# A change to a kernel

A Trainium2 kernel in Tile for eight cores. Each change is traced through the code before it is run; then its result is given, and at the end why.

## The reference

~~~python
import numpy as np
import jax
import jax.numpy as jnp
def _softmax(x, axis=-1):
    return jax.nn.softmax(x, axis=axis)
def _gelu(x):
    return jax.nn.gelu(x, approximate=True)
def _silu(x):
    return jax.nn.silu(x)
def _sigmoid(x):
    return jax.nn.sigmoid(x)
def _layernorm(x, axis=-1, eps=1e-5):
    m = jnp.mean(x, axis=axis, keepdims=True)
    v = jnp.var(x, axis=axis, keepdims=True)
    return (x - m) / jnp.sqrt(v + eps)
def _scatter_add(tgt, idx, src, axis=0):
    return tgt.at[idx].add(src)
def _segment_sum(src, seg, n):
    return jax.ops.segment_sum(src, seg, n)
kernel_name = 'mk_rec_standalone_d1_rec_40f637'
def setup_float32(seed: int = 0):
    np.random.seed(seed)
    _w = jnp.asarray
    def _rec_inputs():
        import jax
        import jax.numpy as jnp
        _rk = jax.random.key(0)
        r_x = 7.22013e-05 + 1.00017 * jax.random.normal(jax.random.fold_in(_rk, 1), (4096, 512), jnp.float32)
        return r_x
    r_x = _rec_inputs()
    def _L0_rec_setup():
        import jax, jax.numpy as jnp
        import numpy as np
        IN, H1, H2, H3, H4, OUT = (512, 2048, 2048, 1024, 512, 1)
        key = jax.random.key(0)
        ks = jax.random.split(key, 12)
        def lin(k, fan_in, fan_out):
            bound = 1.0 / np.sqrt(fan_in)
            k1, k2 = jax.random.split(k)
            W = jax.random.uniform(k1, (fan_out, fan_in), jnp.float32, -bound, bound)
            b = jax.random.uniform(k2, (fan_out,), jnp.float32, -bound, bound)
            return (W, b)
        x = jax.random.normal(ks[0], (16384, IN), jnp.float32)
        cross_w = jnp.ones((IN,), jnp.float32)
        cross_b = jnp.zeros((IN,), jnp.float32)
        W1, b1 = lin(ks[1], IN, H1)
        W2, b2 = lin(ks[2], H1, H2)
        W3, b3 = lin(ks[3], H2, H3)
        W4, b4 = lin(ks[4], H3, H4)
        Wo, bo = lin(ks[5], H4, OUT)
        return {'x': x, 'cross_w': cross_w, 'cross_b': cross_b, 'W1': W1, 'b1': b1, 'W2': W2, 'b2': b2, 'W3': W3, 'b3': b3, 'W4': W4, 'b4': b4, 'Wo': Wo, 'bo': bo}
    _L0_rec_all = _L0_rec_setup()
    _L0_rec_in = {k: v for k, v in _L0_rec_all.items() if k in ('cross_w', 'cross_b', 'W1', 'b1', 'W2', 'b2', 'W3', 'b3', 'W4', 'b4', 'Wo', 'bo', )}
    del _L0_rec_all
    return {
        "r_x": r_x,
        "L0_rec_cross_w": _L0_rec_in["cross_w"],
        "L0_rec_cross_b": _L0_rec_in["cross_b"],
        "L0_rec_W1": _L0_rec_in["W1"],
        "L0_rec_b1": _L0_rec_in["b1"],
        "L0_rec_W2": _L0_rec_in["W2"],
        "L0_rec_b2": _L0_rec_in["b2"],
        "L0_rec_W3": _L0_rec_in["W3"],
        "L0_rec_b3": _L0_rec_in["b3"],
        "L0_rec_W4": _L0_rec_in["W4"],
        "L0_rec_b4": _L0_rec_in["b4"],
        "L0_rec_Wo": _L0_rec_in["Wo"],
        "L0_rec_bo": _L0_rec_in["bo"],
    }
def reference_float32(r_x, L0_rec_cross_w, L0_rec_cross_b, L0_rec_W1, L0_rec_b1, L0_rec_W2, L0_rec_b2, L0_rec_W3, L0_rec_b3, L0_rec_W4, L0_rec_b4, L0_rec_Wo, L0_rec_bo):
    import jax
    import jax.numpy as jnp
    def _L0_rec_ref(x, cross_w, cross_b, W1, b1, W2, b2, W3, b3, W4, b4, Wo, bo):
        import jax, jax.numpy as jnp
        import numpy as np
        IN, H1, H2, H3, H4, OUT = (512, 2048, 2048, 1024, 512, 1)
        xw = x @ cross_w
        h = x * xw[:, None] + cross_b + x
        h = jax.nn.relu(h @ W1.T + b1)
        h = jax.nn.relu(h @ W2.T + b2)
        h = jax.nn.relu(h @ W3.T + b3)
        h = jax.nn.relu(h @ W4.T + b4)
        return h @ Wo.T + bo
    y = _L0_rec_ref(r_x, L0_rec_cross_w, L0_rec_cross_b, L0_rec_W1, L0_rec_b1, L0_rec_W2, L0_rec_b2, L0_rec_W3, L0_rec_b3, L0_rec_W4, L0_rec_b4, L0_rec_Wo, L0_rec_bo)
    return y
_drawn_inputs = setup_float32
def setup_float32(seed=0):
    import zlib
    import numpy as np
    out = dict(_drawn_inputs(seed))
    spreads = {'L0_rec_cross_w': (1.0, 0.2), 'L0_rec_cross_b': (0.0, 0.8)}
    factors = {'L0_rec_b1': 27.041, 'L0_rec_b2': 8.0, 'L0_rec_b3': 8.0, 'L0_rec_b4': 4.327}
    for name, (base, spread) in spreads.items():
        noise = np.random.default_rng([zlib.crc32(name.encode()), seed]).standard_normal(out[name].shape)
        drawn = base * np.exp(spread * noise) if base else spread * noise
        out[name] = jnp.asarray(drawn.astype(out[name].dtype))
    for name, factor in factors.items():
        out[name] = (out[name] * factor).astype(out[name].dtype)
    return out
def setup_inputs():
    return {k: jnp.asarray(v).astype(jnp.bfloat16) for k, v in setup_float32(0).items()}
def reference(**inputs):
    out = reference_float32(**{k: v.astype(jnp.float32) for k, v in inputs.items()})
    return jax.tree.map(lambda v: v.astype(jnp.bfloat16), out)
~~~

## The kernel

This version passes the check below. Lines that stand in the diff are not repeated here, as marked.

~~~python
from concourse import mybir
BF = mybir.dt.bfloat16
F32 = mybir.dt.float32
ACT = mybir.ActivationFunctionType
ALU = mybir.AluOpType
ET = mybir.EngineType
P = 128
T = 512
H = 256
def input_shard_spec():
    return {"r_x": (("core_a", "core_b", "hbm"), None)}
def kernel(tc, ins, outs):
    nc = tc.nc
    out = outs[0]
    x = ins["r_x"]
    W1, W2, W3, W4 = [ins["L0_rec_W%d" % i] for i in (1, 2, 3, 4)]
    with (
        tc.sbuf_pool(name="const", bufs=1) as cp,
# ... lines 19 to 25 stand in the diff
        tc.sbuf_pool(name="scl", bufs=4) as hp,
        tc.psum_pool(name="ps", bufs=8) as pp,
        tc.manual_schedule(),
    ):
        def bank(dtype=F32, n=T, p=P):
            return pp.tile([p, n], dtype, name="ps", tag="ps")
        def shared(tag):
            return (lp if tag == "left" else ip).tile([P, 5 * T], BF, name=tag, tag=tag)
        def four(t, o, n):
            return t[:, o : o + 4 * n].rearrange("p (k n) -> p k n", k=4)
        t = shared("right")
        xT = [four(t, s * 4 * H, H) for s in (0, 1)]
        w1 = []
        wlow = rp.tile([P, 8 * T], BF, name="wlow", tag="raw")
        def load_w1(r, n):
            t = four(shared("left"), 0, n) if n == T else four(wlow, 4 * r, n)
            nc.sync.dma_start_transpose(out=t, in_=W1[r : r + n, :])
            for m in range(n // P):
                w1.append(t[:, :, m * P : (m + 1) * P])
        nc.sync.dma_start_transpose(out=xT[0][:], in_=x[0:H, :])
        load_w1(0, 256)
        nc.sync.dma_start_transpose(out=xT[1][:], in_=x[H:T, :])
        load_w1(256, 256)
        load_w1(512, 256)
        load_w1(768, 256)
        load_w1(1024, 512)
        load_w1(1536, 512)
        raws = []
        for Wl, pairs in ((W2, 8), (W3, 4)):
            for i in range(pairs):
                t = rp.tile([P, 16, 2 * P], BF, name="raw", tag="raw")
                nc.sync.dma_start_transpose(out=t[:], in_=Wl[i * 256 : (i + 1) * 256, :])
                raws.append(t)
        w4 = rp.tile([P, 8, T], BF, name="w4", tag="raw")
        nc.sync.dma_start_transpose(out=w4[:], in_=W4[:, :])
        crow = cp.tile([8, P], BF, name="crow")
        nc.gpsimd.dma_start(out=crow[0:4, :], in_=ins["L0_rec_cross_w"][:].rearrange("(k p) -> k p", p=P))
        nc.gpsimd.dma_start(out=crow[4:8, :], in_=ins["L0_rec_cross_b"][:].rearrange("(k p) -> k p", p=P))
        ident = cp.tile([64, 64], BF, name="ident")
        nc.gpsimd.memset(ident[:], 1.0)
        nc.gpsimd.affine_select(
            out=ident[:], in_=ident[:], compare_op=ALU.is_equal, fill=0.0, base=0,
            pattern=[[-1, 64]], channel_multiplier=1,
        )
        prow = cp.tile([64, P], BF, name="prow")
        off = {}
        r = 0
        for n in ("b1", "b2", "b3", "b4", "Wo"):
            v = ins["L0_rec_" + n]
            src = v[:, :].flatten() if n == "Wo" else v[:]
            k = src.shape[0] // P
            nc.gpsimd.dma_start(out=prow[r : r + k, :], in_=src.rearrange("(k p) -> k p", p=P))
            off[n] = r
            r += k
        npar = r
        bo = cp.tile([1, 1], BF, name="bo")
        nc.gpsimd.dma_start(out=bo[:], in_=ins["L0_rec_bo"][:].unsqueeze(1))
        z = cp.tile([P, T], BF, name="z")
        nc.vector.memset(z[:], 0.0)
        warm = bank()
        for _ in range(6):
            nc.tensor.matmul(warm[:], lhsT=z[:, 0:P], rhs=z[:], start=True, stop=True)
        zf = cp.tile([P, 1], F32, name="zf")
        nc.scalar.activation(zf[:], z[:, 0:1], ACT.Relu)
        cps = bank(BF, 8)
        nc.tensor.transpose(cps[:], crow[:], ident[0:8, 0:8])
        cwb = cp.tile([P, 8], BF, name="cwb")
        nc.vector.tensor_copy(cwb[:], cps[:])
        cbb = cwb[:, 4:8]
        nc.tensor.matmul(warm[:, 0:H], lhsT=z[:, 0:P], rhs=z[:, 0:H], start=True, stop=True)
        cbf = cp.tile([P, 4], F32, name="cbf")
        nc.vector.tensor_copy(cbf[:], cps[:, 4:8])
        xw1 = ip.tile([P, 5 * T // 2], F32, name="right", tag="right")[:, 0:T].rearrange("p (s t) -> p s t", s=2)
        l1t = ip.tile([P, 5 * T // 2], F32, name="right", tag="right")
        h0t = shared("right")
        h0 = [four(h0t, s * 4 * H, H) for s in (0, 1)]
        def cross(s):
            xw = bank()
            for k in range(4):
                nc.tensor.matmul(xw[:, 0:H], lhsT=cwb[:, k : k + 1].to_broadcast([P, P]), rhs=xT[s][:, k, :], start=k == 0, stop=k == 3)
            return xw
        def widen(s, xw):
            nc.scalar.activation(xw1[:, s, :], xw[:, 0:H], ACT.Identity, bias=1.0)
        def scale(s, ks):
            for k in ks:
                t = hp.tile([P, H], F32, name="h0t", tag="h0t")
                nc.vector.tensor_tensor(out=t[:], in0=xw1[:, s, :], in1=xT[s][:, k, :], op=ALU.mult)
                if k:
                    nc.scalar.activation(h0[s][:, k, :], t[:], ACT.Identity, bias=cbf[:, k : k + 1])
                else:
                    nc.gpsimd.tensor_scalar(
                        out=h0[s][:, k, :], in0=t[:], scalar1=cbf[:, k : k + 1], scalar2=None, op0=ALU.add
                    )
        par = cp.tile([P, 64], F32, name="par")
        parb = cp.tile([P, 64], BF, name="parb")
        def params():
            pt = bank(BF, 64)
            nc.tensor.transpose(pt[:, :npar], prow[:npar, :], ident[:npar, :npar])
            nc.vector.tensor_copy(parb[:, :npar], pt[:, :npar])
            nc.vector.tensor_copy(par[:, :npar], pt[:, :npar])
        c1 = cp.tile([P, 2], F32, name="c1")
        def l1(j, s, rhs):
            ps = bank()
            for m in (0, 1):
                for k in range(4):
                    nc.tensor.matmul(
                        ps[:, m * H : (m + 1) * H], lhsT=w1[2 * j + m][:, k, :], rhs=rhs[s][:, k, :],
                        start=k == 0, stop=k == 3, skip_group_check=True,
                    )
            return ps
        def l1_bias():
            ps = bank(n=2)
            for m in (0, 1):
                for k in range(4):
                    nc.tensor.matmul(
                        ps[:, m : m + 1], lhsT=w1[m][:, k, :], rhs=cbb[:, k : k + 1], start=k == 0, stop=k == 3,
                        skip_group_check=True,
                    )
            return ps
        def l1_unscaled(ps, s):
            t = l1t[:, s * T : (s + 1) * T].rearrange("p (m t) -> p m t", m=2)
            nc.vector.tensor_tensor(
                out=t, in0=ps[:].rearrange("p (m t) -> p m t", m=2),
                in1=xw1[:, s : s + 1, :].to_broadcast([P, 2, H]), op=ALU.mult,
            )
            return t
        def l1_evac(src, j, s, bias):
            for m in (0, 1):
                nc.scalar.activation(
                    h1[:, 2 * j + m, s * H : (s + 1) * H], src[:, m * H : (m + 1) * H], ACT.Relu,
                    bias=bias[:, m : m + 1],
                )
        def l1_b(j):
            b = off["b1"] + 2 * j
            return par[:, b : b + 2]
        FORMS = (
            (0, 0, 1, 1, ALU.add), (1, 0, 0, 0, ALU.subtract), (0, 0, 0, 1, ALU.add), (1, 0, 1, 1, ALU.add),
# ... lines 163 to 174 stand in the diff
            def dsum_dd(self, j):
                b11, b21, b12, b22 = self.blocks(j)
                nc.vector.tensor_tensor(out=self.dd[:, j, :], in0=b11, in1=b22, op=ALU.add)
            def dsum_rest(self, j):
                b11, b21, b12, b22 = self.blocks(j)
                h, d, vec = self.h, self.d[j], nc.vector
                vec.tensor_tensor(out=d[:, 1, :], in0=b21, in1=b11, op=ALU.subtract)
                vec.tensor_tensor(out=d[:, 0, :], in0=b12, in1=b22, op=ALU.subtract)
                vec.tensor_tensor(
                    out=d[:, 2:4, :], in0=h[:, 2 * j : 2 * j + 2, 0:H], in1=h[:, 2 * j : 2 * j + 2, H:T], op=ALU.add
                )
            def dsum(self, j):
                self.dsum_dd(j)
                self.dsum_rest(j)
# ... lines 189 to 195 stand in the diff
                    (0, b[0][1], b[1][1], ALU.subtract),
                    (4, b[1][0], b[1][1], ALU.add),
# ... lines 198 to 204 stand in the diff
        dda = cp.tile([P, 8, H], BF, name="dda")
        ddb = cp.tile([P, 8, H], BF, name="ddb")
        R1.sums(da, dda)
# ... lines 208 to 240 stand in the diff
                    nc.tensor.matmul(
                        ps, lhsT=lhs[:, k, :], rhs=rhs(k), start=start and k == 0, stop=k == 3, skip_group_check=True
                    )
        def f32t(name, tag=None):
            return tp.tile([P, H], F32, name=name, tag=tag or name)
        def small(name):
            return qp.tile([P, P], F32, name=name, tag=name)
        class Pair:
            def __init__(self, ws, R, hn, i, b0):
# ... lines 250 to 256 stand in the diff
                    4: lambda k: t[:, 2 * k + 1, P : 2 * P], 5: lambda k: ws.get(2)[:, k, :],
                    6: lambda k: ws.get(1)[:, k, :], 7: lambda k: ws.get(4)[:, k, :],
                }[m]
                rhs = {
                    1: lambda k: self.R.dd[:, k, :], 2: lambda k: h[:, 2 * k, 0:H], 3: lambda k: d[k][:, 0, :],
                    4: lambda k: d[k][:, 1, :], 5: lambda k: h[:, 2 * k + 1, H:T], 6: lambda k: d[k][:, 2, :],
# ... lines 263 to 269 stand in the diff
                    )
            def out(self, r, c, src):
                nc.scalar.activation(
# ... lines 273 to 286 stand in the diff
                pa, pb, pc = bank(), bank(), bank()
# ... lines 288 to 294 stand in the diff
                self.out(1, 0, pb[:, 0:H])
                self.mul(3, pa, False)
                self.out(0, 1, pa[:, 0:H])
# ... lines 298 to 304 stand in the diff
                nc.scalar.copy(s2[:], pb[:, 0:H])
                work()
# ... lines 307 to 410 stand in the diff
        x1w = cross(1)
        p01 = l1(0, 1, xT)
        scale(0, (0, 1))
        widen(1, x1w)
        scale(0, (2, 3))
        scale(1, range(4))
        params()
        pb1 = l1_bias()
        b = off["b1"]
        nc.vector.tensor_tensor(out=c1[:], in0=pb1[:], in1=par[:, b : b + 2], op=ALU.add)
        r0 = l1_unscaled(p00, 0)
        l1_evac(r0.rearrange("p m t -> p (m t)"), 0, 0, c1)
        r1 = l1_unscaled(p01, 1)
        l1_evac(l1(1, 0, h0), 1, 0, l1_b(1))
        l1_evac(r1.rearrange("p m t -> p (m t)"), 0, 1, c1)
        l1_evac(l1(2, 0, h0), 2, 0, l1_b(2))
        R1.dsum(0)
        l1_evac(l1(1, 1, h0), 1, 1, l1_b(1))
        R1.dsum(1)
        l1_evac(l1(2, 1, h0), 2, 1, l1_b(2))
        R1.dsum(2)
# ... lines 432 to 505 stand in the diff
        def relu(o, i, m, eng):
            b = par[:, off["b4"] + m : off["b4"] + m + 1]
            if eng == 0:
                nc.scalar.activation(o, i, ACT.Relu, bias=b)
            else:
                nc.vector.tensor_scalar(out=o, in0=i, scalar1=b, scalar2=0.0, op0=ALU.add, op1=ALU.max)
        wo = off["Wo"]
        one = cp.tile([P, P], BF, name="one")
        nc.gpsimd.memset(one[:], 0.0)
        nc.gpsimd.memset(one[:, 0:1], 1.0)
        wo3 = cp.tile([P, P], BF, name="wo3")
        nc.gpsimd.memset(wo3[:], 0.0)
        nc.gpsimd.tensor_copy(wo3[:, 0:1], parb[:, wo + 3 : wo + 4])
        bof = cp.tile([1, 1], F32, name="bof")
        nc.gpsimd.tensor_copy(bof[:], bo[:])
        r4 = ip.tile([P, 5 * T // 2], F32, name="right", tag="right")[:, 0 : 2 * T].rearrange("p (m t) -> p m t", m=2)
        r42 = lp.tile([P, 5 * T // 2], F32, name="left", tag="left")
        zz = [[hp.tile([P, H], F32, name="zz%d%d" % (j, i), tag="h0t") for i in (0, 1)] for j in (0, 1)]
        z4 = cp.tile([P, T], BF, name="z4")
        l4 = bank()
        for k in (0, 1, 2, 3, 4, 5, 7, 6):
            nc.tensor.matmul(
                l4[:], lhsT=w4[:, k, 2 * P : 3 * P], rhs=h3[:, k, :], start=k == 0, stop=k == 6
            )
        def early():
            late()
            relu(r42[:, 0:T], l4[:], 2, 0)
            for half in (0, 1):
                nc.vector.tensor_scalar(
                    out=zz[0][half][:], in0=r42[:, half * H : (half + 1) * H], scalar1=par[:, wo + 2 : wo + 3],
                    scalar2=None, op0=ALU.mult,
                )
        seen = [0, 0]
        def weigh(m, half):
            sl = slice(half * H, (half + 1) * H)
            n = seen[half]
            seen[half] += 1
            nc.vector.scalar_tensor_tensor(
                out=z4[:, sl] if n else zz[1][half][:], in0=r4[:, m, sl], scalar=par[:, wo + m : wo + m + 1],
                in1=zz[n][half][:], op0=ALU.mult, op1=ALU.add,
            )
        Q = H // 2
        pieces = [slice(0, H), slice(H, H + Q), slice(H + Q, T)]
        h4 = [cp.tile([P, sl.stop - sl.start], BF, name="h4_%d" % i) for i, sl in enumerate(pieces)]
        def block3(i):
            sl = pieces[i]
            n = sl.stop - sl.start
            ps = bank()
            for k in range(8):
                nc.tensor.matmul(
                    ps[:, 0:n], lhsT=w4[:, k, 3 * P : 4 * P], rhs=h3[:, k, sl], start=k == 0, stop=k == 7
                )
            relu(h4[i][:], ps[:, 0:n], 3, i // 2)
        def mid():
# ... lines 560 to 566 stand in the diff
        block3(2)
        py = [bank() for _ in pieces]
        def out_z(i, first):
            sl = pieces[i]
            nc.tensor.matmul(
                py[i][:, 0 : sl.stop - sl.start], lhsT=one[:], rhs=z4[:, sl], start=first, stop=not first
            )
        def out_h(i, first):
            n = pieces[i].stop - pieces[i].start
            nc.tensor.matmul(py[i][:, 0:n], lhsT=wo3[:], rhs=h4[i][:], start=first, stop=not first)
        out_h(1, True)
        out_z(1, False)
        out_z(0, True)
        out_h(0, False)
        out_z(2, True)
        out_h(2, False)
        mine = cp.tile([1, T], BF, name="mine")
        for i in (1, 0, 2):
            sl = pieces[i]
            n = sl.stop - sl.start
            if i == 0:
                nc.scalar.activation(mine[:, sl], py[i][0:1, 0:n], ACT.Identity, bias=bof[:])
            else:
                nc.vector.tensor_scalar(out=mine[:, sl], in0=py[i][0:1, 0:n], scalar1=bof[:], scalar2=None, op0=ALU.add)
        every = cp.tile([1, 8, T], BF, name="every")
        with tc.collective(replica_groups=[list(range(8))], shared_outs=[every[:]], sems=1) as cc:
            (recv,) = cc.sems
            inc = cc.remote_dma_broadcast_einops(every[:], mine[:], remote_sem=recv, repeat="R p f -> S p R f")
            cc.wait_inc(recv, inc, acquire=[every[:]])
        nc.sync.dma_start(out=out[:, :].flatten().rearrange("(o t) -> o t", o=1), in_=every[:].rearrange("p r f -> p (r f)"))
~~~

## The check

Each version is built for the chip and then run in the instruction-level simulator with its race detector on. The run must end, and the outputs must be finite and agree with the reference within bounds. A version can fail by a data race, a semaphore race, a deadlock, NaN or inf, wrong values, a read of memory that it has not written, or a refusal by the build. The simulator fills memory that was never written with NaN and refuses most reads of bytes that still belong to an earlier tile. Tile gives a tile its slot at its first write; tiles of one tag take their slots in the order in which the code first writes them, while other ready work may be reordered; a deadlock over slots is found when the kernel is built. The race detector takes semaphore waits and drains, with what follows from them, as order. Queue order serves between TensorE's matmuls and transposes, except in the row-tile case below; on another engine it does not order a compute instruction's write after an earlier compute instruction's read, whatever the distance. It also counts as data races, when nothing orders them, two engines on one PSUM bank and 32-partition quadrant, reads included; two matmuls from different row tiles of one tiling mode into one bank and quadrant; and two Pool instructions in which different Q7 cores both read or both write the same 16 partitions, the cores being counted from each operand's start partition. A wait on an engine's compute instruction covers its earlier compute instructions. Most reads of SBUF or PSUM bytes last written under another tensor's name are refused, padding included.

## Change 1, to the kernel above

~~~diff
--- before.py
+++ after.py
@@ -19,7 +19,7 @@
         tc.sbuf_pool(name="raw", bufs=4) as rp,
         tc.sbuf_pool(name="sums", bufs=2) as sp,
         tc.sbuf_pool(name="diag", bufs=4) as gp,
-        tc.sbuf_pool(name="left", bufs=2) as lp,
+        tc.sbuf_pool(name="left", bufs=3) as lp,
         tc.sbuf_pool(name="right", bufs=4) as ip,
         tc.sbuf_pool(name="small", bufs=1) as qp,
         tc.sbuf_pool(name="tmp", bufs=2) as tp,
@@ -163,12 +163,13 @@
             (0, 1, 1, 1, ALU.subtract),
         )
         class Right:
-            def __init__(self, name, n):
-                self.h = cp.tile([P, 2 * n, T], BF, name=name)
+            def __init__(self, h):
+                self.h = h
                 self.inner = [None, None]
             def sums(self, d, dd):
                 self.d, self.dd = d, dd
-                self.src = [dd, self.h[:, ::2, 0:H]]
+            def src(self, i, k):
+                return self.d[k][:, 3, :] if i else self.dd[:, k, :]
             def blocks(self, j):
                 h = self.h
                 return h[:, 2 * j, 0:H], h[:, 2 * j + 1, 0:H], h[:, 2 * j, H:T], h[:, 2 * j + 1, H:T]
@@ -189,7 +190,7 @@
             def insum(self, i, kk, eng):
                 if not self.inner[i]:
                     self.inner[i] = shared("right")[:].rearrange("p (n k t) -> p n k t", n=5, k=4)
-                b = [[self.src[i][:, 2 * kk + r, c * P : (c + 1) * P] for c in (0, 1)] for r in (0, 1)]
+                b = [[self.src(i, 2 * kk + r)[:, c * P : (c + 1) * P] for c in (0, 1)] for r in (0, 1)]
                 for n, l, r, op in (
                     (2, b[0][0], b[1][1], ALU.add),
                     (1, b[1][0], b[0][0], ALU.subtract),
@@ -198,7 +199,7 @@
                     (3, b[0][0], b[0][1], ALU.add),
                 ):
                     eng.tensor_tensor(out=self.inner[i][:, n, kk, :], in0=l, in1=r, op=op)
-        R1 = Right("h1", 8)
+        R1 = Right(cp.tile([P, 16, T], BF, name="h1"))
         h1 = R1.h
         da = [cp.tile([P, 4, H], BF, name="da%d" % j) for j in range(8)]
         db = [cp.tile([P, 4, H], BF, name="db%d" % j) for j in range(8)]
@@ -208,33 +209,32 @@
         class WSums:
             def __init__(self, t):
                 self.t, self.n = t, t.shape[1] // 2
-                self.s, self.s03 = None, {}
+                self.s = {}
                 self.a = [[t[:, c::2, r * P : (r + 1) * P] for c in (0, 1)] for r in (0, 1)]
             def sum(self, n, eng):
-                if n in (0, 3):
-                    self.s03[n] = gp.tile([P, 8, P], BF, name="s%d" % n, tag="s%d" % n)
-                elif not self.s:
-                    self.s = sp.tile([P, 3, 8, P], BF, name="ws", tag="ws")
+                pool = gp if n in (0, 4) else sp
+                self.s[n] = pool.tile([P, 8, P], BF, name="s%d" % n, tag="s%d" % n)
                 f = FORMS[n]
                 eng.tensor_tensor(out=self.get(n), in0=self.a[f[0]][f[1]], in1=self.a[f[2]][f[3]], op=f[4])
             def get(self, n):
-                t = self.s03[n][:] if n in (0, 3) else self.s[:, {1: 0, 2: 1, 4: 2}[n]]
-                return t[:, : self.n, :]
+                return self.s[n][:, : self.n, :]
         class Inner:
             def __init__(self, i, wa, wb):
                 self.i = i
                 self.s = shared("left")[:].rearrange("p (n k m) -> p n k m", n=5, k=4)
-                self.a = [[w.s03[3 * i][:, c::2, :] for c in (0, 1)] for w in (wa, wb)]
+                self.w = wa, wb
+            @property
+            def a(self):
+                return [[w.s[4 * self.i][:, c::2, :] for c in (0, 1)] for w in self.w]
             def sum(self, n, eng):
                 f = FORMS[n]
                 eng.tensor_tensor(out=self.s[:, n], in0=self.a[f[0]][f[1]], in1=self.a[f[2]][f[3]], op=f[4])
             def mul(self, R, n, ps, start):
-                S, D, B = self.s, R.inner[self.i], R.src[self.i]
-                lhs = [S[:, 0], self.a[0][0], S[:, 2], S[:, 3], self.a[1][1], S[:, 1], S[:, 4]]
+                S, D = self.s, R.inner[self.i]
                 lhs = {1: S[:, 0], 2: S[:, 3], 3: self.a[0][0], 4: self.a[1][1], 5: S[:, 2], 6: S[:, 1], 7: S[:, 4]}[n]
                 rhs = {
-                    1: lambda k: D[:, 2, k, :], 2: lambda k: B[:, 2 * k, 0:P], 3: lambda k: D[:, 0, k, :],
-                    4: lambda k: D[:, 1, k, :], 5: lambda k: B[:, 2 * k + 1, P:H], 6: lambda k: D[:, 3, k, :],
+                    1: lambda k: D[:, 2, k, :], 2: lambda k: R.src(self.i, 2 * k)[:, 0:P], 3: lambda k: D[:, 0, k, :],
+                    4: lambda k: D[:, 1, k, :], 5: lambda k: R.src(self.i, 2 * k + 1)[:, P:H], 6: lambda k: D[:, 3, k, :],
                     7: lambda k: D[:, 4, k, :],
                 }[n]
                 for k in range(4):
@@ -250,7 +250,7 @@
                 self.ws, self.R, self.hn = ws, R, hn
                 self.lo, self.hi = 2 * i, 2 * i + 1
                 self.bl, self.bh = [par[:, b0 + m : b0 + m + 1] for m in (self.lo, self.hi)]
-            def mul(self, m, ps, start):
+            def mul(self, m, ps, start, ks=None):
                 ws, h, d, t = self.ws, self.R.h, self.R.d, self.ws.t
                 lhs = {
                     1: lambda k: ws.get(0)[:, k, :], 2: lambda k: ws.get(3)[:, k, :], 3: lambda k: t[:, 2 * k, 0:P],
@@ -263,7 +263,7 @@
                     7: lambda k: d[k][:, 3, :],
                 }[m]
                 n = ws.n
-                for k in range(n):
+                for k in ks or range(n):
                     nc.tensor.matmul(
                         ps[:, 0:H], lhsT=lhs(k), rhs=rhs(k), start=start and k == 0, stop=k == n - 1,
                         skip_group_check=True,
@@ -273,14 +273,16 @@
                     self.hn[:, self.hi if r else self.lo, c * H : (c + 1) * H], src, ACT.Relu,
                     bias=self.bh if r else self.bl,
                 )
-            def last(self, pa, pb, vu, vy):
+            def last_u(self, pb, v, work):
                 self.mul(7, pb, False)
                 u = f32t("u", "uy")
-                nc.vector.tensor_tensor(out=u[:], in0=vu[:], in1=pb[:, 0:H], op=ALU.add)
+                nc.vector.tensor_tensor(out=u[:], in0=v[:], in1=pb[:, 0:H], op=ALU.add)
                 self.out(0, 0, u[:])
+                work()
+            def last_y(self, pa, v):
                 self.mul(6, pa, False)
                 y = f32t("y", "uy")
-                nc.vector.tensor_tensor(out=y[:], in0=vy[:], in1=pa[:, 0:H], op=ALU.add)
+                nc.vector.tensor_tensor(out=y[:], in0=v[:], in1=pa[:, 0:H], op=ALU.add)
                 self.out(1, 1, y[:])
             def plain(self, work, mid=None):
                 vec = nc.vector
@@ -288,7 +290,7 @@
                 q = self.start(pa, pb, work[0])
                 work[1]()
                 self.mul(1, pc, True)
-                v = f32t("v", "vy")
+                v = f32t("v")
                 vec.tensor_tensor(out=v[:], in0=pc[:, 0:H], in1=q[:], op=ALU.subtract)
                 work[2]()
                 self.mul(4, pb, False)
@@ -298,7 +300,8 @@
                 work[3]()
                 if mid:
                     mid()
-                self.last(pa, pb, v, v)
+                self.last_u(pb, v, work[4])
+                self.last_y(pa, v)
             def start(self, pa, pb, work):
                 self.mul(2, pb, True)
                 s2 = f32t("s2")
@@ -307,104 +310,111 @@
                 self.mul(5, pa, True)
                 s5 = f32t("s5")
                 nc.scalar.copy(s5[:], pa[:, 0:H])
-                q = f32t("q", "vu")
+                q = f32t("q")
                 nc.vector.tensor_tensor(out=q[:], in0=s2[:], in1=s5[:], op=ALU.add)
                 return q
-            def first(self, work, M, N):
-                vec, act, R = nc.vector, nc.scalar, self.R
+            def first(self, work, M, K):
+                act, R = nc.scalar, self.R
                 def add(o, a, b, op=ALU.add):
-                    vec.tensor_tensor(out=o, in0=a, in1=b, op=op)
+                    nc.vector.tensor_tensor(out=o, in0=a, in1=b, op=op)
                 pa, pb = bank(), bank()
-                ibm, iam, ic = [bank()[:, 0:H] for _ in range(3)]
-                ibm, iam, icn, icm = ibm[:, 0:P], iam[:, 0:P], ic[:, 0:P], ic[:, P:H]
-                m1n, vim = f32t("m1"), small("vim")
-                if N:
-                    ibn, ian = [bank()[:, 0:P] for _ in range(2)]
-                    s2, s2n, vin = f32t("s2"), f32t("s2"), small("vin")
-                    self.mul(5, pa, True)
-                    q = f32t("s5")
-                    act.copy(q[:], pa[:, 0:H])
-                    work[0]()
+                q = self.start(pa, pb, work[0])
+                ib, ia, ic = [bank()[:, 0:P] for _ in range(3)]
+                c2, c5, qi, vi, w = [small(n + "m") for n in ("c2", "c5", "qi", "vi", "w")]
+                v, m1, m7 = f32t("v"), f32t("m1"), None
+                M.mul(R, 2, ib, True)
+                act.copy(c2[:], ib)
+                M.mul(R, 5, ia, True)
+                act.copy(c5[:], ia)
+                add(qi[:], c2[:], c5[:])
+                M.mul(R, 1, ic, True)
+                add(vi[:], ic, qi[:], ALU.subtract)
+                M.mul(R, 4, ib, False)
+                act.copy(m1[:, 0:P], ib)
+                M.mul(R, 3, ia, False)
+                add(v[:, P:H], ia, q[:, P:H], ALU.subtract)
+                add(w[:], vi[:], q[:, 0:P], ALU.subtract)
+                work[1]()
+                self.mul(4, pb, False, range(4))
+                M.mul(R, 7, ib, False)
+                add(v[:, 0:P], w[:], ib)
+                self.mul(4, pb, False, range(4, 8))
+                self.out(1, 0, pb[:, 0:H])
+                if K:
+                    kb, ka, kc = ic, bank()[:, 0:P], pb[:, 0:P]
+                    c2, c5, qi, vk, w = [small(n + "k") for n in ("c2", "c5", "qi", "vi", "w")]
+                    m7, u, t = f32t("m7"), f32t("u", "uy"), f32t("t", "s2")
+                    add(t[:], v[:], pb[:, 0:H])
+                    K.mul(R, 2, kb, True)
+                    act.copy(c2[:], kb)
+                    K.mul(R, 5, ka, True)
+                    act.copy(c5[:], ka)
+                    work[2]()
+                    add(qi[:], c2[:], c5[:])
+                    M.mul(R, 6, ia, False)
+                    add(m1[:, P:H], vi[:], ia)
+                    K.mul(R, 1, kc, True)
+                    add(vk[:], kc, qi[:], ALU.subtract)
+                    K.mul(R, 4, kb, False)
+                    act.copy(m7[:, 0:P], kb)
+                    K.mul(R, 3, ka, False)
+                    add(u[:, P:H], t[:, P:H], ka)
+                    add(w[:], t[:, 0:P], vk[:])
                 else:
-                    q = self.start(pa, pb, work[0])
-                vu = f32t("v", "vy") if not N else f32t("vu")
-                inn = ([(N, ibn, ian, icn, vin, "n")] if N else []) + [(M, ibm, iam, icm, vim, "m")]
-                tmp = []
-                for I, ib, ia, ic, vi, n in inn:
-                    c2, c5, qi = [small(x + n) for x in ("c2", "c5", "qi")]
-                    I.mul(R, 2, ib, True)
-                    act.copy(c2[:], ib)
-                    I.mul(R, 5, ia, True)
-                    act.copy(c5[:], ia)
-                    tmp.append((qi, c2, c5))
-                for qi, c2, c5 in tmp:
-                    add(qi[:], c2[:], c5[:])
-                for (I, ib, ia, ic, vi, n), t in zip(inn, tmp):
-                    I.mul(R, 1, ic, True)
-                    add(vi[:], ic, t[0][:], ALU.subtract)
-                if N:
-                    N.mul(R, 4, ibn, False)
-                    act.copy(s2n[:, 0:P], ibn)
-                    N.mul(R, 3, ian, False)
-                    act.copy(s2[:, P:H], ian)
-                M.mul(R, 4, ibm, False)
-                act.copy(m1n[:, 0:P], ibm)
-                M.mul(R, 3, iam, False)
-                add(vu[:, P:H], iam, q[:, P:H], ALU.subtract)
-                w = small("w")
-                add(w[:], vim[:], q[:, 0:P], ALU.subtract)
-                work[1]()
-                self.mul(4, pb, bool(N))
-                if N:
-                    N.mul(R, 7, ibn, False)
-                    add(s2[:, 0:P], vin[:], ibn)
-                    c21 = f32t("c21")
-                    add(c21[:], s2[:], pb[:, 0:H])
-                    self.out(1, 0, c21[:])
-                    N.mul(R, 6, ian, False)
-                    add(s2n[:, P:H], vin[:], ian)
-                else:
-                    self.out(1, 0, pb[:, 0:H])
-                M.mul(R, 7, ibm, False)
-                add(vu[:, 0:P], w[:], ibm)
-                M.mul(R, 6, iam, False)
-                add(m1n[:, P:H], vim[:], iam)
-                vy = vu
-                if N:
-                    vy = f32t("vy")
-                    add(vy[:], vu[:], s2[:], ALU.subtract)
-                work[2]()
+                    work[2]()
                 self.mul(3, pa, False)
                 self.out(0, 1, pa[:, 0:H])
-                work[3]()
-                self.last(pa, pb, vu, vy)
-                return m1n, s2n if N else None
-            def second(self, work, m1, s2):
-                vec, act = nc.vector, nc.scalar
+                if K:
+                    work[3]()
+                    K.mul(R, 7, kb, False)
+                    add(u[:, 0:P], w[:], kb)
+                    self.out(0, 0, u[:])
+                    K.mul(R, 6, ka, False)
+                    add(m7[:, P:H], vk[:], ka)
+                    work[4]()
+                else:
+                    M.mul(R, 6, ia, False)
+                    add(m1[:, P:H], vi[:], ia)
+                    work[3]()
+                    self.last_u(pb, v, work[4])
+                self.last_y(pa, v)
+                return m1, m7
+            def second(self, work, m1, m7):
+                vec = nc.vector
                 pa, pb = bank(), bank()
-                if s2:
-                    s5, vu, vy, c21 = f32t("s5"), f32t("vu"), f32t("vy"), f32t("c21")
+                v = f32t("v")
+                if m7:
+                    s2, s5, q, u = f32t("s2"), f32t("s5"), f32t("q"), f32t("u", "uy")
                     self.mul(5, pa, True)
-                    act.copy(s5[:], pa[:, 0:H])
+                    nc.scalar.copy(s5[:], pa[:, 0:H])
                     work[0]()
-                    vec.tensor_tensor(out=vu[:], in0=m1[:], in1=s5[:], op=ALU.subtract)
-                    vec.tensor_tensor(out=vy[:], in0=vu[:], in1=s2[:], op=ALU.subtract)
-                    work[1]()
-                    self.mul(4, pb, True)
-                    vec.tensor_tensor(out=c21[:], in0=s2[:], in1=pb[:, 0:H], op=ALU.add)
-                    self.out(1, 0, c21[:])
-                else:
-                    q = self.start(pa, pb, work[0])
-                    vu = vy = f32t("v", "vy")
-                    vec.tensor_tensor(out=vu[:], in0=m1[:], in1=q[:], op=ALU.subtract)
+                    self.mul(2, pb, True)
+                    nc.scalar.copy(s2[:], pb[:, 0:H])
+                    vec.tensor_tensor(out=q[:], in0=s2[:], in1=s5[:], op=ALU.add)
+                    vec.tensor_tensor(out=v[:], in0=m1[:], in1=q[:], op=ALU.subtract)
+                    t = f32t("t", "s2")
+                    vec.tensor_tensor(out=t[:], in0=v[:], in1=m7[:], op=ALU.add)
+                    self.mul(3, pa, False)
+                    self.out(0, 1, pa[:, 0:H])
                     work[1]()
                     self.mul(4, pb, False)
                     self.out(1, 0, pb[:, 0:H])
-                work[2]()
-                self.mul(3, pa, False)
-                self.out(0, 1, pa[:, 0:H])
-                work[3]()
-                self.last(pa, pb, vu, vy)
+                    vec.tensor_tensor(out=u[:], in0=t[:], in1=pb[:, 0:H], op=ALU.add)
+                    self.out(0, 0, u[:])
+                    for g in (2, 3, 4):
+                        work[g]()
+                else:
+                    q = self.start(pa, pb, work[0])
+                    vec.tensor_tensor(out=v[:], in0=m1[:], in1=q[:], op=ALU.subtract)
+                    work[1]()
+                    self.mul(4, pb, False)
+                    self.out(1, 0, pb[:, 0:H])
+                    work[2]()
+                    self.mul(3, pa, False)
+                    self.out(0, 1, pa[:, 0:H])
+                    work[3]()
+                    self.last_u(pb, v, work[4])
+                self.last_y(pa, v)
         x0w = cross(0)
         widen(0, x0w)
         p00 = l1(0, 0, xT)
@@ -432,74 +442,78 @@
         W = [WSums(r) for r in raws] + [WSums(w4[:, :, 0 : 2 * P])]
         def sums(*ws):
             return lambda: [W[x].sum(n, nc.vector) for x, n in ws if x < 13]
+        R1.insum(0, 0, nc.gpsimd)
         W[0].sum(4, nc.gpsimd)
         for j in range(3, 8):
             for half in (0, 1):
                 l1_evac(l1(j, half, h0), j, half, l1_b(j))
             if j < 7:
                 R1.dsum(j)
+            if j in (3, 5):
+                R1.insum(0, j // 2, nc.gpsimd)
             if j == 5:
                 sums((0, 3), (0, 2))()
             if j > 5:
-                sums((0, 6 * (j - 6) % 5))()
-        R2, R3 = Right("h2", 8), Right("h3", 4)
+                sums((j - 6, 0))()
+        R2, R3 = Right(cp.tile([P, 16, T], BF, name="h2")), Right(h1[:, 0:8, :])
         R2.sums(db, ddb)
         R3.sums(da, dda)
         none = lambda: None
-        M = N = rest = None
+        rest = K = None
+        M = Inner(0, W[0], W[1])
+        M.sum(3, nc.vector)
+        M.sum(2, nc.vector)
+        M.sum(0, nc.gpsimd)
+        def S(w, n):
+            return lambda: w < 13 and W[w].sum(n, nc.vector)
+        def I(R, i, kk):
+            return lambda: R.insum(i, kk, nc.vector)
+        def D(x):
+            if x == 0:
+                return [lambda: R1.dsum_dd(7), I(R1, 0, 3), lambda: R1.dsum_rest(7)]
+            if x == 8:
+                return [lambda: R2.dsum_dd(7), I(R2, 0, 3), lambda: R2.dsum_rest(7), I(R2, 1, 3)]
+            return [lambda: R2.dsum(x - 1) if x < 8 else R3.dsum(x - 9)]
+        def N(n):
+            return lambda: nxt[1].sum(n, nc.vector)
+        plan = {
+            0: [D(0), [S(0, 1), S(1, 3)], [S(1, 2)], [], [S(1, 1)]],
+            1: [D(1) + [S(2, 0), S(3, 0)], [S(2, 3)], [S(2, 2)], [S(2, 1), I(R1, 1, 0), I(R1, 1, 1)], []],
+            2: [D(2) + [S(4, 0)], [S(3, 3)], [S(3, 2)], [I(R1, 1, 2), S(3, 1)], []],
+            3: [D(3) + [S(5, 0)], [S(4, 3), I(R1, 1, 3)], [S(4, 2)], [I(R2, 0, 0), I(R2, 1, 0)], [N(4), N(1)]],
+        }
+        for x in (4, 6, 8, 10):
+            plan[x] = [
+                [S(x + 2, 0)] + D(x) + [S(x, 1)], [S(x + 3, 0)], [S(x + 1, 2)], [S(x + 1, 3)], [S(x + 1, 1), S(x + 2, 3)],
+            ]
+            plan[x + 1] = [
+                [S(x + 2, 2)] + D(x + 1) + ([I(R2, 0, x // 2 - 1)] if x < 8 else []),
+                [I(R2, 1, x // 2 - 1)] if x < 8 else [], [N(4), N(1)] if x < 10 else [S(12, 1)], [], [],
+            ]
         for x in range(12):
             R, Rn, i, bn = (R1, R2, x, "b2") if x < 8 else (R2, R3, x - 8, "b3")
             p = Pair(W[x], R, Rn.h, i, off[bn])
-            one, deep = x > 1 and x % 2 == 0, x >= 8
-            def w0():
-                if x == 0:
-                    R1.dsum(7)
-                    sums((1, 0))()
-                elif x == 8:
-                    R2.insum(1, 3, nc.vector)
-                    R2.dsum_dd(7)
-                    R2.insum(0, 3, nc.vector)
-                    R2.dsum_rest(7)
-                else:
-                    Rn.dsum(i - 1)
-                    if x == 1:
-                        for kk in range(4):
-                            R1.insum(0, kk, nc.vector)
-                    elif one and Rn is R2:
-                        R2.insum(0, i // 2 - 1, nc.vector)
-                if x < 11:
-                    sums((x + 2, 0))()
-                if x in (7, 9):
-                    sums((x + 2, 3))()
-            def w1():
-                if one and deep:
-                    N.sum(4, nc.vector)
-                    N.sum(1, nc.vector)
-                if 3 not in W[x + 1].s03:
-                    sums((x + 1, 3))()
-            def w2():
-                sums((x + 1, 2))()
-                if Rn is R2 and x % 2 and x > 1:
-                    R2.insum(1, i // 2 - 1, nc.vector)
-            work = [w0, w1, w2, sums((x + 1, 1))]
-            if one:
+            work = [lambda g=g: [f() for f in plan[x][g]] for g in range(5)]
+            if x % 2 == 0:
                 M.sum(4, nc.gpsimd)
                 M.sum(1, nc.gpsimd)
-            W[x + 1].sum(4, nc.gpsimd)
-            if x < 2:
-                p.plain(work)
-            elif one:
-                rest = p.first(work, M, N)
+                for w in (1, 2) if x == 0 else (x + 2, x + 3):
+                    if w < 13:
+                        W[w].sum(4, nc.gpsimd)
+                rest = p.first(work, M, K)
             else:
+                nxt = None
+                if x < 11:
+                    nxt = [Inner(0, W[x + 1], W[x + 2]), Inner(1, W[x + 1], W[x + 2]) if x > 2 else None]
                 p.second(work, *rest)
-            if x % 2 and x < 11:
-                M, N = Inner(0, W[x + 1], W[x + 2]), None
-                if x > 6:
-                    N = Inner(1, W[x + 1], W[x + 2])
-                for n in (3, 2, 0):
-                    for I in (N, M):
-                        if I:
-                            I.sum(n, nc.gpsimd)
+                if nxt:
+                    M, K = nxt
+                    for Z in nxt:
+                        if Z:
+                            for n in (2, 3, 0):
+                                Z.sum(n, nc.gpsimd)
+                if x == 1:
+                    W[3].sum(4, nc.gpsimd)
         def late():
             R3.dsum(3)
         h3 = R3.h
@@ -560,7 +574,7 @@
             weigh(1, 0)
             weigh(0, 1)
             block3(1)
-        Pair(W[12], R3, r4, 0, off["b4"]).plain([early, none, none, none], mid)
+        Pair(W[12], R3, r4, 0, off["b4"]).plain([early, none, none, none, none], mid)
         weigh(0, 0)
         weigh(1, 1)
         block3(0)
~~~

### Trace

1. The diff, hunk by hunk.
- Pool `left` goes from 2 to 3 slots.
- `Right` takes its tile. `src` becomes a method, `dd` for 0 and `d[k][:, 3, :]` for 1.
- `insum` uses it. R1 wraps the `h1` tile.
- `WSums` keeps one tile per form: s0 and s4 in `gp` (4 slots each), s1, s2, s3 in `sp` (2 each). `Inner` works on s0 or s4.
- `Pair.mul` gets `ks`. `last` splits into `last_u` and `last_y`. `plain` takes five work groups.
- `first` and `second` share M1 and, with K, M7 between two pairs. PSUM banks pa, pb, ib, ia, ic, ka; tags v, q, s2, s5, uy, m1, m7, and small tags.
- The driver uses a `plan`. R3 lives in `h1[:, 0:8, :]`, and R1's inner sums start early. The final `plain` gets five entries.

2. Space. The h3 tile goes (8 x 512 x 2 = 8192 B). `left` grows by 5 x 512 x 2 = 5120 B, and the small tags go from 9 to 10 (512 B). The `sp` pool was 2 x 6144 and is 3 x 2 x 2048, equal. The `tmp` pool keeps seven tags (v, s2, s5, q, uy, m1, m7). Use falls.

3. Algebra, outer. FORMS give s0=A11+A22, s1=A21-A11, s2=A11+A12, s3=A21+A22, s4=A12-A22; d[3]=B21+B22. `plain`: v=M1-M2-M5. pb=M2+M4+M7, so u=M1+M4-M5+M7, and pa=M5+M3+M6, so y=M1-M2+M3+M6. Both are Strassen's.

4. `first`, M part. The inner rows are pairs x and x+1, the columns token halves. ib=M2+M4 goes to `m1[:, 0:P]`, C21 for pair x+1. ia=M5+M3 less q gives `v[:, P:H]`. w=vi-q, plus ib after M7, gives `v[:, 0:P]`. ia after M6 plus vi gives `m1[:, P:H]`. All halves are written before a full read. `mul(4, pb, False, range(4))` and `range(4, 8)` together cover k 0 to 7, with stop at 7.

5. `first`, K part. `t = v + pb` has pb=M2+M4; u needs only the inner M7: `u[:, P:H]` from ka=M5+M3, `u[:, 0:P]` from w plus kb after M7. m7 gets kb=M2+M4 and vk+ka. `second` with m7: t=v+m7, u=t+M2+M4. Correct.

6. Does kc in pb's bank spoil an accumulation? `K.mul(R, 1, kc, True)` clears pb's bits, but this branch calls no `self.mul(7, pb...)`; pb's last readers, `self.out(1, 0, pb...)` and the add into t, come before. kb reuses ic after vi was read. The bank's new group starts with a clear, as the Trainium skill's PSUM page asks.

7. Do ScalarE and VectorE collide on pb? `self.out(1, 0, pb[:, 0:H])` and the adds into t (first) or u (second) read one bank on two engines with no matmul between. The PSUM page says read against read raises a collision too. Tile serializes any same-bank pair of two engines within a tensor, and pb is one tile. That closes it, though it is the newest kind of access here. No added add takes two PSUM inputs, and no Pool operand is PSUM.

8. Inner right sums. R1: `insum(0, 0)` follows `R1.dsum(1)` and reads dd 0, 1. At j=3 kk=1 reads dd 2, 3 after `dsum(3)`; at j=5 kk=2 reads 4, 5; kk=3 sits in D(0) after `dsum_dd(7)`. D(0) runs inside `self.start`, before any `M.mul`. R1's inner 1: kk 0, 1 in plan 1, 2 in plan 2, 3 in plan 3; first used at x=4. R2: kk=0 at plan 3 (dsum 0, 1 done at x=1, 2), kk=1 at plan 5, kk=2 at plan 7, kk=3 in D(8). All are written before x=8.

9. Slots of `right` (4), in first-write order: xT, xw1, h0t, l1t, then R1 inner 0 in xT's slot (last read by `scale(1, ...)` and `l1(0, 1, xT)`, earlier), R1 inner 1 in xw1's (last read by r1), R2's two in those of h0t and l1t, r4 in R1 inner 0's. Each displaced reader comes earlier.

10. Slots of `left` (3): two w1 blocks in 0 and 1, M(x=0) in 2, M(x=2) in 0 after the l1 loop. At x=3 `N(4)` writes K first, in 1, then M(x=4) in 2, freed after x=0. At x=5: K in 0 (M of x=2 done), M in 2 (M of x=4 done). x=7: 1, then 2; x=9: 0, then 2; r42 in 1, whose K served x=8. No first write waits on a later reader.

11. Slots of s0 and s4 (4). W4.s0 at x=2 displaces W0.s0, read only through x=0; W7.s0 at x=4 displaces W3.s0, read through M at x=2. W4.s4 and W5.s4 at x=2 displace those of W0 and W1, read by mul 7 at x=0 and 1. W6 and W7 at x=4 displace W2 and W3, done by x=3. W12 displaces W9, done at x=8. W3.s4 is written after x=1, ready for x=3.

12. Slots of s1, s2, s3 (2). W5.s3 at x=4 group 3 displaces W3's; W6.s3 in group 4 displaces W4.s3, read in `start`. `plan[5]` writes W6.s2 over W4's. W4.s1 at x=4 displaces W2's; W5.s1 displaces W3's. The last: W12.s3 in plan 10, s2 and s1 in plan 11, over W10's. Each form is written before its pair: W0.s1 in plan 0 group 1, before `last_y`.

13. Raw loads. At x=2 `W[5].sum(4)` needs raw 5, which reuses raw 1's slot; raw 1 is last read at x=1. At x=4 raw 7 needs raw 3, done at x=3. w4 needs raw 8, done at x=8. Nothing earlier waits on these.

14. Does h3 inside h1 clobber anything? Pairs with x<8 alone read `h1` through R1; the writes of h3 begin in pair 8. Both go by the one h1 tile, so Tile sees the overlap and no other tensor's name is read. `R3.dsum(0)` rewrites da at x=9, after R1's last use at x=7.

15. Python names. `nxt` is bound before `p.second` calls N. `plan` rows have five groups, and every branch calls each group once. `K` is None at x=0 and 2, matching m7 None for 1 and 3.

16. The forms, slots and orders traced all close. The riskiest new access is the pair of reads of pb by ScalarE and VectorE, closed by Tile's same-bank serialization. The forecast is a pass.

Verdict before the run: it passes the check (chance of passing: 83 in 100).

### Result

The version passed the check.

## Why change 1 passed

A near version gave wrong values:

~~~text
AssertionError: relative error 8.507206e-01 > 2e-2
assert 0.8507206131853682 < 0.02
~~~

From that version to this one (the hunks that bear on the fault; 4 others are left out):

~~~diff
--- before.py
+++ after.py
@@ -336,12 +336,14 @@
                 add(w[:], vi[:], q[:, 0:P], ALU.subtract)
                 work[1]()
-                self.mul(4, pb, False)
-                self.out(1, 0, pb[:, 0:H])
+                self.mul(4, pb, False, range(4))
                 M.mul(R, 7, ib, False)
                 add(v[:, 0:P], w[:], ib)
+                self.mul(4, pb, False, range(4, 8))
+                self.out(1, 0, pb[:, 0:H])
                 if K:
                     kb, ka, kc = ic, bank()[:, 0:P], pb[:, 0:P]
                     c2, c5, qi, vk, w = [small(n + "k") for n in ("c2", "c5", "qi", "vi", "w")]
-                    m7, u = f32t("m7"), f32t("u", "uy")
+                    m7, u, t = f32t("m7"), f32t("u", "uy"), f32t("t", "s2")
+                    add(t[:], v[:], pb[:, 0:H])
                     K.mul(R, 2, kb, True)
                     act.copy(c2[:], kb)
@@ -355,14 +359,12 @@
                     act.copy(m7[:, 0:P], kb)
                     K.mul(R, 3, ka, False)
-                    add(u[:, P:H], v[:, P:H], ka)
-                    add(w[:], v[:, 0:P], vk[:])
+                    add(u[:, P:H], t[:, P:H], ka)
+                    add(w[:], t[:, 0:P], vk[:])
                 else:
                     work[2]()
                 self.mul(3, pa, False)
                 self.out(0, 1, pa[:, 0:H])
-                M.mul(R, 6, ia, False)
                 if K:
                     work[3]()
-                    add(m1[:, P:H], vi[:], ia)
                     K.mul(R, 7, kb, False)
                     add(u[:, 0:P], w[:], kb)
@@ -390,11 +393,13 @@
                     vec.tensor_tensor(out=q[:], in0=s2[:], in1=s5[:], op=ALU.add)
                     vec.tensor_tensor(out=v[:], in0=m1[:], in1=q[:], op=ALU.subtract)
-                    vec.tensor_tensor(out=u[:], in0=v[:], in1=m7[:], op=ALU.add)
+                    t = f32t("t", "s2")
+                    vec.tensor_tensor(out=t[:], in0=v[:], in1=m7[:], op=ALU.add)
                     self.mul(3, pa, False)
                     self.out(0, 1, pa[:, 0:H])
-                    self.out(0, 0, u[:])
                     work[1]()
                     self.mul(4, pb, False)
                     self.out(1, 0, pb[:, 0:H])
+                    vec.tensor_tensor(out=u[:], in0=t[:], in1=pb[:, 0:H], op=ALU.add)
+                    self.out(0, 0, u[:])
                     for g in (2, 3, 4):
                         work[g]()
~~~

The outer sum is easiest to break in the pairs with an inner K, from pair 4 to pair 11. There `last_u`, which adds all of pb to v, is not called. Output block (0, 0) needs M1+M4-M5+M7, while `v` is M1-M2-M5. So pb, holding M2+M4, must be added apart from M7. In `first`, `add(t[:], v[:], pb[:, 0:H])` does this; it stands before `K.mul(R, 1, kc, True)` overwrites that bank as kc. In `second`, `u` is `t` plus pb, with `t` being v+m7.

The near version adds M7 to `v` directly: `add(u[:, P:H], v[:, P:H], ka)`, `add(w[:], v[:, 0:P], vk[:])`, and in `second` `in0=v[:], in1=m7[:]` into u. Its block (0, 0) is M1-M2-M5+M7, short by M2+M4, in all eight of those pairs. Everything stays ordered and finite, so only the comparison sees it: `0.8507206131853682 < 0.02` fails. The split of `mul` and the moved M6 leave the sums unchanged by the algebra; neither was run alone. The deciding rule is the Strassen identity, read from the code. Clearing pb for a new group is safe by the Trainium skill's PSUM page, since its old sum has been read.

On a chip. No chip run of this version is shown, and a pass in the simulator leaves that open.

The trace in hindsight. The forecast was right. Step 5 decided it: it followed pb=M2+M4 into t and on to u in `first`, and straight into u in `second`; step 6 added that pb is read before kc reuses its bank. Step 8 is false in "All are written before x=8": R2's kk=3 sums stand in `D(8)`, which runs in pair 8's `work[0]`, inside `self.start`; they precede pair 8's first `M.mul`. Step 12 is likewise false in "Each form is written before its pair": s1 of W0, W4, W6, W8 and W10 is written inside its own pair, though before the `self.mul(6, pa, False)` in `last_y` that reads it. The result settles, for the simulator, step 7's doubt over ScalarE and VectorE both reading pb. The other recounted figures (10 small tags, 7 tmp tags, 3 left slots) agree with the code.

To carry over. When a fast-matrix-product kernel replaces a shared final add by separate paths, expand each output block into its products on every path, and check that an accumulator is read in full before its bank is reused.
